# A change to a kernel

A Trainium2 kernel in raw Bass. Each change is traced through the code before it is run; then its result is given, and at the end why.

## The inputs

From the reference program:

~~~python
kernel_name = 'mk_flamingo_gated_d1_seqx_r4_0e168e'
~~~

The reference program's inputs, by name, type and shape:

~~~text
x: float32 [4, 1024, 256]
ctx_1024: float32 [4, 77, 256]
mask_BxS2_if1: int32 [4, 77]
g_xattn: float32 [1]
g_ffn: float32 [1]
L0_xattn_Wq: float32 [256, 256]
L0_xattn_Wk: float32 [256, 256]
L0_xattn_Wv: float32 [256, 256]
L0_xattn_Wo: float32 [256, 256]
L0_ffn_Wr: float32 [48, 256]
L0_ffn_W1: float32 [48, 4, 256, 256]
L0_ffn_b1: float32 [48, 4, 256]
L0_ffn_W2: float32 [48, 4, 256, 64]
L0_ffn_b2: float32 [48, 4, 64]
~~~

## The kernel

This version passes the check below. Parts that the changes do not touch are left out, as marked.

~~~python
from contextlib import ExitStack
import concourse.bass as bass
from concourse import mybir
F32 = mybir.dt.float32
BF16 = mybir.dt.bfloat16
I32 = mybir.dt.int32
U32 = mybir.dt.uint32
ALU = mybir.AluOpType
ACT = mybir.ActivationFunctionType
AX = mybir.AxisListType
one = bass.ds
P = 128
B, N, D = 4, 1024, 256
NK = 77
H, DK = 16, 16
DV = DK + 1
E, S, M, KO = 48, 4, 256, 64
KC = D // P
TOK = B * N
NT = TOK // P
CAP = int(1.5 * TOK / E)
EPS = 1e-5
HH = H // KC
FLAT = HH * NK
BANKS = ((0, 5), (5, 10), (10, 16))
CH = 124
NCH = -(-FLAT // CH)
# ... lines 28 to 35 stand in the diff
MASKED = -1e30
TAKEN = -3e38
GROUPS = ((0, 4), (4, 8), (8, 10))
PIECES = (((0, 5),), ((5, 8), (8, 10)), ((10, 16),))
# ... lines 40 to 47 stand in the diff
V_CTX = V_BIAS + B + KC
V_KEYS = V_CTX + HH
V_VALUES = V_KEYS + 2 * B
# ... lines 51 to 59 stand in the diff
    return a, n, a // NK, (a + n - 1) // NK - a // NK + 1
def there(k, lag):
    return not isinstance(k, int) or 0 <= k - lag < NT
def past(t, back):
    return not isinstance(t, int) or t >= back
def apart(eng, s, value):
# ... lines 66 to 71 stand in the diff
    out_rows = out.rearrange("b n d -> (b n) d")
    with ExitStack() as ctx:
        def sb(name, shape, dt=F32):
            return ctx.enter_context(nc.sbuf_tensor(name, shape, dt))
        score_ps = ctx.enter_context(nc.psum_tensor("score_ps", [P, 4, 512], F32))
        bank = [ctx.enter_context(nc.psum_tensor(f"bank{i}", [P, 512], F32)) for i in range(4)]
# ... lines 78 to 87 stand in the diff
        xg_in = [ctx.enter_context(nc.semaphore(f"xg_in{i}")) for i in range(4)]
        xall = sb("xall", [P, NT, D])
        wq, wk, wv, wo = (sb(n, [P, KC, D]) for n in ("wq", "wk", "wv", "wo"))
        kblk = sb("kblk", [P, B * KC, FLAT])
# ... lines 92 to 97 left out
        ident = sb("ident", [P, P])
        ident16 = sb("ident16", [P, P], BF16)
        head_of = sb("head_of", [P, HH])
        minus_half = sb("minus_half", [P, 1])
        gate_in = sb("gate_in", [P, 2])
        filler = sb("filler", [1, 4])
        gate = sb("gate", [P, 2])
        xn = sb("xn", [P, 2, D])
        xT = sb("xT", [P, 2, KC, P])
        qT = sb("qT", [P, 2, KC, P])
        prob = sb("prob", [P, 2, H * NK])
        probT = sb("probT", [P, 2, KC * NCH, P])
# ... lines 110 to 116 left out
        after = B * D + KC * B * NK
# ... lines 118 to 120 left out
        top = sb("top", [P, 2, H])
        den = sb("den", [P, 2, H])
        o_sb = sb("o_sb", [P, 2, D])
# ... lines 124 to 137 stand in the diff
        slot_of = sb("slot_of", [P, E], U32)
        pick = sb("pick", [P, W], U32)
        meta = sb("meta", [P, W, 2])
# ... lines 141 to 160 stand in the diff
        pv_psum, lg_psum = score_ps[:, 3, 0:H * DV], score_ps[:, 3, H * DV:H * DV + P]
        h_psum = [score_ps[:, 2 * v:2 * v + 2, :].rearrange("p a (m t) -> p (a m) t", t=P) for v in range(2)]
        def block_ps(q):
            c, i = divmod(q, NCH)
            _, n, _, nh = chunk(i)
# ... lines 166 to 172 left out
        def _(sp):
            def load_x(b, u):
                sp.dma_start(xpairs[:, 4 * b:4 * b + 4, u, :],
                             x[b, u * HALF:(u + 1) * HALF, :].rearrange("(j p) d -> p j d", p=P)
                             ).then_inc(x_in[2 * b + u], 16)
            def load_weights(e, i):
                sp.dma_start(w1[i][:], W1[one(e, 1)][0].rearrange("s (p c) m -> p s c m", c=KC)).then_inc(w_in[i], 16)
                sp.dma_start(w2[i][:], W2[one(e, 1)][0].rearrange("s (p c) k -> p s c k", c=2)).then_inc(w_in[i], 16)
                sp.dma_start(b2r[i][:], b2[one(e, 1)].rearrange("a s k -> a (s k)").broadcast_to([P, D])
                             ).then_inc(w_in[i], 16)
            def store_normed(b, j, u):
                sp.wait_ge(s["x2_ready"], 8 * b + 2 * j + u + 1)
                sp.dma_start(normed[one((8 * b + j + 4 * u) * P, P)], x2[:, u, :]).then_inc(x2_stored[u], 16)
            sp.dma_start(ctx_sb, ctx_in.rearrange("b k d -> k b d")).then_inc(s["ctx_in"], 16)
# ... lines 187 to 193 stand in the diff
            with sp.Fori(0, B) as b:
                with sp.Fori(0, 4) as j:
                    store_normed(b, j, 0)
                    store_normed(b, j, 1)
                for u in range(2):
                    sp.dma_start(out[one(b, 1)][0][u * HALF:(u + 1) * HALF].rearrange("(j p) d -> p j d", p=P),
                                 xpairs[:, one(4 * b, 4), u, :]).then_inc(s["out_stored"], 16)
# ... lines 201 to 205 left out
            sp.wait_ge(s["out_stored"], 16 * 2 * B)
        @block.gpsimd
        def _(pool):
            made = [0]
            def make(ins):
                made[0] += 1
                ins.then_inc(s["consts"], 1)
                pool.wait_ge(s["consts"], made[0])
            def affine(t, compare, fill, base, pattern, channel):
                make(pool.affine_select(out=t, in_=t, compare_op=compare, fill=fill, base=base, pattern=pattern,
                                        channel_multiplier=channel))
# ... lines 217 to 220 left out
            make(pool.memset(head_of[:], 1.0))
            affine(head_of[:], ALU.is_ge, 0.0, 0, [[-DK, HH]], 1)
# ... lines 223 to 229 stand in the diff
            for b in range(B):
# ... lines 231 to 273 stand in the diff
                pool.indirect_dma_start(meta[:, i, :], None, table,
                                        bass.IndirectOffsetOnAxis(ap=pick[:, i:i + 1], axis=0)
                                        ).then_inc(meta_in[i], 16)
            def gather_tokens(e, uses, i):
                pool.wait_ge(meta_in[i], apart(pool, s, 16 * uses + 16))
                if past(e, 4):
                    pool.wait_ge(s["xg_ps"], apart(pool, s, e - 3))
# ... lines 281 to 283 left out
            def scatter(e, i):
                pool.wait_ge(s["yo_ready"], apart(pool, s, e + 1))
                if past(e, 1):
                    pool.wait_ge(s["scattered"], apart(pool, s, 16 * e))
                pool.indirect_dma_start(out_rows, bass.IndirectOffsetOnAxis(ap=meta[:, i, 0:1].bitcast(U32), axis=0),
                                        yo[:, i % 2, :], None, compute_op=ALU.add).then_inc(s["scattered"], 16)
            def expert(it, i, last):
                e = W * it + i
                if not last or i + AHEAD < W:
                    gather_tokens(e + AHEAD, it + (i + AHEAD) // W, (i + AHEAD) % W)
                scatter(e, i)
# ... lines 295 to 308 stand in the diff
                for i in range(W):
# ... lines 310 to 312 left out
            pool.wait_ge(s["scattered"], 16 * E)
        @block.vector
        def _(dve):
            prep = [0]
            def link(ins):
                prep[0] += 1
                ins.then_inc(s["v_prep"], 1)
# ... lines 320 to 331 left out
            dve.wait_ge(s["consts"], C_HEADS)
# ... lines 333 to 344 left out
            for q in range(KC * NCH):
                _, n, _, nh = chunk(q % NCH)
                link(dve.tensor_copy(vblk[0:n, :, q, 0:nh * DV], block_ps(q)))
            dve.wait_ge(s["p_prep"], 5)
            link(dve.tensor_copy(wrT[:], bank[2][:, 0:KC * E].rearrange("p (c e) -> p c e", c=KC)))
            link(dve.tensor_copy(b1T[:].rearrange("p n c -> p c n"),
# ... lines 351 to 375 stand in the diff
                    dve.tensor_tensor(p[:, 0:H - 1, :].rearrange("p (q h) k -> p q h k", q=3), sc,
                                      top[:, v, 0:H - 1].rearrange("p (q h a) -> p q h a", q=3, a=1)
# ... lines 378 to 534 stand in the diff
                dve.wait_ge(s["xg_ps"], e + 1)
                dve.tensor_copy(xgT[:, v, :, :], bank[2][:, D * v:D * v + D].rearrange("p (c t) -> p c t", c=KC)
# ... lines 537 to 559 left out
        def _(act):
            for dst, src in ((mask_row, mask.rearrange("(a b) k -> a b k", a=1).broadcast_to([P, B, NK])),
# ... lines 562 to 566 left out
                act.dma_start(dst, src, allow_slow_non_contiguous=True).then_inc(s["small_in"], 16)
            act.preload_act_table(ACT.Exp)
            act.wait_ge(s["small_in"], 16 * 6)
            act.activation(gate[:], gate_in[:], ACT.Tanh).then_inc(s["a_prep"], 1)
            act.wait_ge(s["p_prep"], 2)
            act.wait_ge(s["consts"], C_HEADS)
            keys = kblk[:].rearrange("p (b c) (h k) -> p b c h k", c=KC, h=HH)
# ... lines 574 to 579 stand in the diff
                    act.activation(dst[:, v, :, :], src.rearrange("p (c t) -> p c t", c=KC), ACT.Copy, scale=scale
                                   ).then_inc(s[done], 1)
                def probs_out(g):
                    t, v = k - DLAG, (u + DLAG) % 2
                    q0, q1 = GROUPS[g]
# ... lines 585 to 590 stand in the diff
                    probs_out(0)
                    probs_out(1)
                if there(k, TLAG):
                    turn_out(k - TLAG, (u + TLAG) % 2, "q_ps", q_psum, qT, "q_sb", DK ** -0.5)
                if there(k, DLAG):
                    probs_out(2)
                if there(k, OLAG):
                    turn_out(k - OLAG, (u + OLAG) % 2, "oT_ps", ot_ps, oT, "oT_sb")
                if there(k, GLAG):
                    turn_out(k - GLAG, (u + GLAG) % 2, "x2T_ps", xt_ps, x2T, "x2T_sb")
                if there(k, SLAG):
# ... lines 602 to 612 stand in the diff
            for k in range(2 * FIRST_PAIR):
                step(k, k % 2)
            with act.Fori(FIRST_PAIR, LAST_PAIR) as n:
                for u in range(2):
# ... lines 617 to 630 stand in the diff
                for m in range(NM):
                    act.wait_ge(s["h_ps"], 2 * e + m // 4 + 1)
                    if m == 0 and past(e, 2):
                        act.wait_ge(s["y2_ps"], e - 1)
                    act.activation(hT[:, i % 2, m, :], h_psum[i % 2][:, m, :], ACT.Gelu,
                                   bias=b1T[:].rearrange("p n c -> p (n c)")[:, one(NM * e + m, 1)]
                                   ).then_inc(s["h_act"], 1)
            for i in range(W):
                expert(0, i)
# ... lines 640 to 646 stand in the diff
            pe.wait_ge(s["consts"], C_SHIFTED)
# ... lines 648 to 666 left out
            for q in range(KC * NCH):
                a, n, h0, nh = chunk(q % NCH)
                for h in range(nh):
                    at = CH - (NK * (h0 + h) - a)
# ... lines 671 to 682 left out
            pe.wait_ge(s["consts"], C_ALL)
            def turn(dst, src, v, done):
                for c in range(KC):
                    mm = pe.transpose(dst[:, c * P:(c + 1) * P], src[:, v, c * P:(c + 1) * P], ident[:])
                mm.then_inc(s[done], 1)
            def turn_probs(k, u, g):
# ... lines 689 to 696 left out
                for q in range(q0, q1):
                    a, n, _, _ = chunk(q % NCH)
# ... lines 699 to 701 left out
            def step(k, u):
                if there(k, SLAG):
# ... lines 704 to 708 left out
                    for q, pieces in enumerate(PIECES):
                        first, n = BANKS[q][0], (BANKS[q][1] - BANKS[q][0]) * NK
# ... lines 711 to 719 left out
                if there(k, TLAG):
                    t, v = k - TLAG, (u + TLAG) % 2
                    pe.wait_ge(s["xn_ready"], t + 1)
                    if there(k, GLAG + 1):
                        pe.wait_ge(s["x2T_sb"], k - GLAG)
# ... lines 725 to 744 left out
                if there(k, DLAG):
# ... lines 746 to 749 left out
                    if there(k, GLAG + 1):
                        pe.wait_ge(s["lg_sb"], k - GLAG)
                    for q in range(KC * NCH):
                        _, n, h0, nh = chunk(q % NCH)
# ... lines 754 to 758 left out
                if there(k, GLAG):
                    t, v = k - GLAG, (u + GLAG) % 2
                    pe.wait_ge(s["x2_ready"], t + 1)
# ... lines 762 to 770 left out
                if there(k, GLAG):
                    t, v = k - GLAG, (u + GLAG) % 2
                    pe.wait_ge(s["x2T_sb"], t + 1)
                    if past(t, 1):
                        pe.wait_ge(s["lg_sb"], t)
                    if there(k, DLAG):
                        pe.wait_ge(s["o_ready"], k - DLAG + 1)
# ... lines 778 to 783 left out
            with pe.Fori(FIRST_PAIR, LAST_PAIR) as n:
                for u in range(2):
                    step(2 * n + u, u)
# ... lines 787 to 793 stand in the diff
                    pe.wait_ge(s["xg_sb"], e - 1)
                for c in range(KC):
                    mm = pe.transpose(bank[2][:, D * (i % 2) + c * P:D * (i % 2) + (c + 1) * P], xg[i % 4][:, c::2],
# ... lines 797 to 855 left out
~~~

## The check

Each version is built for the chip and then run in the instruction-level simulator with its race detector on. The run must end, and the outputs must be finite and agree with the reference within bounds. A version can fail by a data race, a semaphore race, a deadlock, NaN or inf, wrong values, a read of memory that it has not written, or a refusal by the build. The simulator fills memory that was never written with NaN and refuses most reads of bytes that still belong to an earlier tile. The race detector takes semaphore waits and drains, with what follows from them, as order. Queue order serves between TensorE's matmuls and transposes, except in the row-tile case below; on another engine it does not order a compute instruction's write after an earlier compute instruction's read, whatever the distance. It also counts as data races, when nothing orders them, two engines on one PSUM bank and 32-partition quadrant, reads included; two matmuls from different row tiles of one tiling mode into one bank and quadrant; and two Pool instructions in which different Q7 cores both read or both write the same 16 partitions, the cores being counted from each operand's start partition. A wait on an engine's compute instruction covers its earlier compute instructions. Most reads of SBUF or PSUM bytes last written under another tensor's name are refused, padding included.

## Change 1, to the kernel above

~~~diff
--- before.py
+++ after.py
@@ -28,8 +28,15 @@
 HALF = N // 2
 G2 = 64
 LP = G2 + E
+LT = 4
+GT = LT // 2
+NG = NT // LT
+NL = 2 * NG
+GB = NG // B
+SORT = CAP.bit_length() - 1
 ROUNDS = CAP // 8
-NL = 2 * B
+RS = ROUNDS // LT
+STEPS = NG * LT
 W = 8
 LOOPS = E // W
 NM = S * 2
@@ -40,8 +47,7 @@
 WIDE = 5
 TLAG, SLAG, DLAG, OLAG, GLAG = 1, 2, 3, 4, 5
 FIRST_PAIR, LAST_PAIR = 4, NT // 2
-PICK = 14
-LAST_STEP = PICK + (B - 1) * 8
+PICK = GLAG + LT
 META = 6
 AHEAD = 3
 V_BIAS = 3
@@ -51,9 +57,10 @@
 V_BLOCKS = V_VALUES + KC * NCH
 V_PARAMS = V_BLOCKS + 2
 C_IDENT, C_SHIFTED, C_HEADS, C_ALL = 2, 4, 7, 14
+C_MERGE = C_ALL + 15
 A_GATE = 1
 A_KEYS = A_GATE + HH
-MERGE_MAX, MERGE_PLACE, MERGE_TABLE = 38, 70, 74
+MERGE_LIM, MERGE_PLACE, MERGE_SUM = 21, 49, 52
 def chunk(i):
     a = CH * i
     n = min(CH, FLAT - a)
@@ -66,6 +73,10 @@
     value = value if isinstance(value, int) else eng.to_reg(value)
     eng.wait_ge(s["ready"], 1)
     return value
+def sort_stage(dve, a, b, n, w):
+    av, bv = (t[:, 0:n * CAP].rearrange("p (m t w) -> p m t w", t=2, w=w) for t in (a, b))
+    return (dve.tensor_tensor(bv[:, :, 0, :], av[:, :, 0, :], av[:, :, 1, :], ALU.max),
+            dve.tensor_tensor(bv[:, :, 1, :], av[:, :, 0, :], av[:, :, 1, :], ALU.min))
 def build(nc, x, ctx_in, mask, g_xattn, g_ffn, Wq, Wk, Wv, Wo, Wr, W1, b1, W2, b2, out):
     normed = nc.dram_tensor("normed", [TOK, D], F32, kind="Internal").ap()
     table = nc.dram_tensor("table", [E * NL * CAP, 2], F32, kind="Internal").ap()
@@ -78,10 +89,10 @@
         names = """ready ctx_in wts_in small_in consts v_prep a_prep p_prep
             stat1 aggr1 var1 rstd1 xn_ready xT_ps xT_sb q_ps q_sb s_ps top_done s_sub p_exp pt_ps pt_sb pv_ps den_done
             o_ready oT_ps oT_sb y_ps x1_ready stat2 aggr2 var2 rstd2 x2_ready x2T_ps x2T_sb lg_ps lg_sb
-            work_ready eight places taken filed out_stored merge exp_done turn table_stored slots_ready
+            eight places taken filed out_stored premerge ids_done merge exp_done turn table_stored slots_ready
             picked xg_ps xg_sb h_ps h_act y2_ps yb_done yo_ready scattered""".split()
         s = {n: ctx.enter_context(nc.semaphore(n)) for n in names}
-        x_in = [ctx.enter_context(nc.semaphore(f"x_in{i}")) for i in range(NL)]
+        x_in = [ctx.enter_context(nc.semaphore(f"x_in{i}")) for i in range(2 * B)]
         x2_stored = [ctx.enter_context(nc.semaphore(f"x2_stored{i}")) for i in range(2)]
         w_in = [ctx.enter_context(nc.semaphore(f"w_in{i}")) for i in range(W)]
         meta_in = [ctx.enter_context(nc.semaphore(f"meta_in{i}")) for i in range(W)]
@@ -124,14 +135,14 @@
         oT = sb("oT", [P, 2, KC, P])
         x2 = sb("x2", [P, 2, D])
         x2T = sb("x2T", [P, 2, KC, P])
-        ln1 = [sb(f"ln1_{n}", [P, 2, w]) for n, w in (("st", 6), ("mv", 2), ("var", 1), ("rstd", 1))]
-        ln2 = [sb(f"ln2_{n}", [P, 2, w]) for n, w in (("st", 6), ("mv", 2), ("var", 1), ("rstd", 1))]
-        logit = sb("logit", [LP, HALF])
-        work = sb("work", [LP, HALF])
-        m8 = sb("m8", [LP, 2, 8])
-        i8 = sb("i8", [LP, 2, 8], U32)
-        lval = sb("lval", [LP, B * ROUNDS, 8])
-        lidx = sb("lidx", [LP, B * ROUNDS, 8], U32)
+        ln1 = [sb(f"ln1_{n}", [P, 2, w]) for n, w in (("st", 6), ("mv", 2), ("var", 1), ("rstd", 2))]
+        ln2 = [sb(f"ln2_{n}", [P, 2, w]) for n, w in (("st", 6), ("mv", 2), ("var", 1), ("rstd", 2))]
+        logit = sb("logit", [LP, GB * GT * P])
+        m8 = sb("m8", [LP, 2, RS, 8])
+        i8 = sb("i8", [LP, 2, RS, 8], U32)
+        lval = sb("lval", [LP, NG, CAP])
+        lidx = sb("lidx", [LP, NG, CAP], BF16)
+        lval_by_step, lidx_by_step = (a[:].rearrange("p g (s w) -> p (g s) w", s=LT) for a in (lval, lidx))
         w1 = [sb(f"w1_{i}", [P, S, KC, M]) for i in range(W)]
         w2 = [sb(f"w2_{i}", [P, S, 2, KO]) for i in range(W)]
         b2r = [sb(f"b2r_{i}", [P, D]) for i in range(W)]
@@ -141,20 +152,34 @@
         hT = probT[:, :, 0:NM, :]
         xg = [xn[:, 0, :], xn[:, 1, :]] + [qT[:, a].rearrange("p c t -> p (c t)") for a in range(2)]
         xgT, yb, yo = xT, o_sb, x2
-        listbase_i = sb("listbase_i", [E, NL], I32)
-        listbase = sb("listbase", [E, NL])
-        slot_i = lval[0:E].rearrange("p r w -> p (r w)")[:, 0:CAP].bitcast(I32)
-        slot_f = sb("slot_f", [E, CAP])
-        row_i = sb("row_i", [E, 1], I32)
-        row_f = sb("row_f", [E, 1])
-        small = sb("small", [E, 16, NL])
-        free = kblk[0:E].rearrange("p a f -> p (a f)")
-        vals8, ids, flags = (free[:, i * NL * CAP:(i + 1) * NL * CAP].rearrange("p (l c) -> p l c", l=NL)
-                             for i in range(3))
-        sort_a, sort_b = (free[:, 3 * NL * CAP + i * 4 * CAP:3 * NL * CAP + (i + 1) * 4 * CAP] for i in range(2))
-        expo = free[:, 4 * NL * CAP:4 * NL * CAP + CAP]
-        tab = prob[0:E].rearrange("p a f -> p (a f)")[:, 0:NL * CAP * 2].rearrange("p (l c w) -> p l c w", l=NL, w=2)
-        best_of, place_of = sort_a[:, 0:CAP], sort_b[:, 0:CAP]
+        listbase_i = sb("listbase_i", [LP, NG], I32)
+        listbase = sb("listbase", [LP, NG])
+        slot_i = lval[:, 0, :].bitcast(I32)
+        base_i = lval[:, 1, :].bitcast(I32)
+        slot_f = sb("slot_f", [LP, CAP])
+        base_f = sb("base_f", [LP, CAP])
+        both = sb("both", [LP, E])
+        lim = sb("lim", [LP, 2])
+        wz = sb("wz", [LP, 2])
+        counts = sb("counts", [LP, 2, NG])
+        cuts = sb("cuts", [LP, 2, NG])
+        cnt = sb("cnt", [E, 2, NL])
+        cut = sb("cut", [E, 2, NL])
+        run = sb("run", [E, 4, NG + NL])
+        small = sb("small", [E, 3, NL])
+        need, avail, eq = small[:, 0, 0:1], small[:, 1, :], small[:, 2, :]
+        free = kblk[0:LP].rearrange("p a f -> p (a f)")
+        at = [0]
+        def take(n):
+            at[0] += n
+            return free[:, at[0] - n:at[0]]
+        above, at_least, vexp = (take(NG * CAP).rearrange("p (l c) -> p l c", l=NG) for _ in range(3))
+        ahead_a, ahead_b = take(3 * CAP), take(3 * CAP)
+        sort_a, sort_b = take(CAP), take(CAP)
+        lower, expo, place = take(CAP)[0:E], take(CAP)[0:E], take(CAP)
+        best = sort_a[0:E]
+        ids_f = probT[0:LP].rearrange("p a q t -> p (a q t)")[:, 0:NG * CAP].rearrange("p (l c) -> p l c", l=NG)
+        tab = prob[0:LP].rearrange("p a f -> p (a f)")[:, 0:NG * CAP * 2].rearrange("p (l c w) -> p l c w", l=NG, w=2)
         xpairs = xall[:].rearrange("p (n u) d -> p n u d", u=2)
         xt_ps, q_psum = bank[2][:, 0:D], bank[2][:, D:2 * D]
         ot_ps, y_psum = bank[3][:, 0:D], bank[3][:, D:2 * D]
@@ -187,7 +212,7 @@
             load_x(0, 0)
             for dst, src in ((wk, Wk), (wv, Wv), (wq, Wq), (wo, Wo)):
                 sp.dma_start(dst[:], src.rearrange("(k p) n -> p k n", p=P)).then_inc(s["wts_in"], 16)
-            for i in range(1, NL):
+            for i in range(1, 2 * B):
                 load_x(i // 2, i % 2)
             for i in range(W):
                 load_weights(i, i)
@@ -223,7 +248,7 @@
             affine(head_of[:], ALU.is_ge, 0.0, DK - 1, [[DK, HH]], -1)
             make(pool.memset(minus_half[:], -0.5))
             make(pool.memset(logit[:], 0.0))
-            for i, (n, by) in enumerate((("filed", 4), ("taken", 1), ("work_ready", 1), ("ready", 1))):
+            for i, (n, by) in enumerate((("filed", 4), ("taken", ROUNDS + 1), ("ready", 1))):
                 pool.memset(filler[:, i:i + 1], 0.0).then_inc(s[n], by)
             make(pool.tensor_copy(ident16[:], ident[:]))
             pool.wait_ge(s["v_prep"], V_BIAS)
@@ -231,43 +256,58 @@
                 make(pool.affine_select(out=bias_tab[:, 2 * b, :], in_=row_bias[:, b, :], compare_op=ALU.is_ge,
                                         fill=MASKED, base=0, pattern=[[-1, NK]], channel_multiplier=1))
             assert made[0] == C_ALL
-            make(pool.iota(listbase_i[:], pattern=[[HALF, NL]], base=0, channel_multiplier=0))
+            make(pool.iota(listbase_i[:], pattern=[[N, B], [GT * P, GB]], base=0, channel_multiplier=0))
+            make(pool.iota(listbase_i[G2:LP], pattern=[[N, B], [GT * P, GB]], base=HALF, channel_multiplier=0))
             make(pool.iota(slot_i, pattern=[[1, CAP]], base=0, channel_multiplier=0))
-            make(pool.iota(row_i[:], pattern=[[0, 1]], base=0, channel_multiplier=NL * CAP))
+            make(pool.memset(base_f[:], 0.0))
+            make(pool.iota(base_i, pattern=[[1, CAP]], base=0, channel_multiplier=NL * CAP))
             make(pool.tensor_copy(listbase[:], listbase_i[:]))
             make(pool.tensor_copy(slot_f[:], slot_i))
-            make(pool.tensor_copy(row_f[:], row_i[:]))
+            make(pool.tensor_copy(base_f[0:E], base_i[0:E]))
+            for t in (both, lim, counts, cuts, run):
+                make(pool.memset(t[:], 0.0))
+            make(pool.tensor_copy(both[0:E], ident[0:E, 0:E]))
+            make(pool.tensor_copy(both[G2:LP], ident[0:E, 0:E]))
+            assert made[0] == C_MERGE
             def rstd(t, u, ln, ready, mid, done):
                 _, mv, var, to = ln
                 pool.wait_ge(s[ready], apart(pool, s, t + 1))
                 pool.tensor_scalar(var[:, u, :], mv[:, u, 1:2], EPS, None, ALU.add).then_inc(s[mid], 1)
-                pool.wait_ge(s[mid], t + 1)
-                pool.tensor_tensor(to[:, u, :], var[:, u, :], minus_half[:], ALU.pow).then_inc(s[done], 1)
-            def file(r, rr):
-                pool.wait_ge(s["places"], r + 1)
-                pool.tensor_copy(lval[:, one(r, 1), :], m8[:, rr:rr + 1, :]).then_inc(s["filed"], 1)
-                pool.tensor_copy(lidx[:, one(r, 1), :], i8[:, rr:rr + 1, :]).then_inc(s["filed"], 1)
-            def step(k, u, picking):
+                pool.wait_ge(s[mid], 2 * t + 1)
+                pool.tensor_tensor(to[:, u, 0:1], var[:, u, :], minus_half[:], ALU.pow).then_inc(s[mid], 1)
+                pool.wait_ge(s[mid], apart(pool, s, 2 * t + 2))
+                pool.tensor_scalar(to[:, u, 1:2], mv[:, u, 0:1], to[:, u, 0:1], -1.0, ALU.mult, ALU.mult
+                                   ).then_inc(s[done], 1)
+            def file(q, v):
+                pool.wait_ge(s["places"], RS * q + RS)
+                pool.tensor_copy(lval_by_step[:, one(q, 1), :], m8[:, v:v + 1].rearrange("p a r w -> p a (r w)")
+                                 ).then_inc(s["filed"], 1)
+                pool.tensor_copy(lidx_by_step[:, one(q, 1), :], i8[:, v:v + 1].rearrange("p a r w -> p a (r w)")
+                                 ).then_inc(s["filed"], 1)
+            def step(k, u):
                 if there(k, 0):
                     rstd(k, u, ln1, "aggr1", "var1", "rstd1")
+                if past(k, PICK + 1):
+                    file(k - PICK - 1, (u + PICK + 1) % 2)
                 if there(k, OLAG):
                     rstd(k - OLAG, (u + OLAG) % 2, ln2, "aggr2", "var2", "rstd2")
-                if picking:
-                    for rr in range(2):
-                        file(2 * (k - PICK) + rr, rr)
-            for k in range(2 * FIRST_PAIR):
-                step(k, k % 2, False)
-            with pool.Fori(FIRST_PAIR, PICK // 2) as n:
+            for k in range(PICK + 1):
+                step(k, k % 2)
+            with pool.Fori((PICK + 1) // 2, LAST_PAIR) as n:
                 for u in range(2):
-                    step(2 * n + u, u, False)
-            with pool.Fori(PICK // 2, LAST_PAIR) as n:
-                for u in range(2):
-                    step(2 * n + u, u, True)
-            for k in range(NT, LAST_STEP):
-                step(k, k % 2, True)
-            with pool.Fori((B - 1) * ROUNDS // 2, B * ROUNDS // 2) as n:
-                for rr in range(2):
-                    file(2 * n + rr, rr)
+                    step(2 * n + u, u)
+            for k in range(NT, NT + GLAG):
+                step(k, k % 2)
+            q = NT + GLAG - PICK - 1
+            file(q, q % 2)
+            assert q + 1 == STEPS - LT
+            for q in range(STEPS - LT, STEPS):
+                file(q, q % 2)
+            pool.wait_ge(s["filed"], 2 * STEPS + 4)
+            pool.tensor_tensor(ids_f, lidx[:], listbase[:].rearrange("p (l a) -> p l a", a=1)
+                               .broadcast_to([LP, NG, CAP]), ALU.add).then_inc(s["ids_done"], 1)
+            pool.wait_ge(s["ids_done"], 1)
+            pool.tensor_copy(tab[:, :, :, 0].bitcast(U32), ids_f).then_inc(s["ids_done"], 1)
             def gather_meta(e, i):
                 pool.tensor_copy(pick[:, i:i + 1], slot_of[:, one(e, 1)]).then_inc(s["picked"], 1)
                 pool.wait_ge(s["picked"], apart(pool, s, e + 1))
@@ -295,14 +335,16 @@
                 if not last or i + META < W:
                     gather_meta(e + META, (i + META) % W)
             pool.wait_ge(s["slots_ready"], 1)
-            pool.wait_ge(s["table_stored"], 16)
+            pool.wait_ge(s["table_stored"], 32)
             for u in range(2):
                 pool.wait_ge(x2_stored[u], 16 * NT // 2)
             pool.wait_ge(s["out_stored"], 16 * 2 * B)
-            for e in range(META):
+            for e in range(AHEAD):
                 gather_meta(e, e)
             for e in range(AHEAD):
                 gather_tokens(e, 0, e)
+            for e in range(AHEAD, META):
+                gather_meta(e, e)
             for i in range(W):
                 expert(0, i, False)
             with pool.Fori(1, LOOPS - 1) as it:
@@ -351,25 +393,36 @@
                                  bank[3][:, 0:2 * E * S].rearrange("p (c n) -> p c n", c=2)))
             assert prep[0] == V_PARAMS
             dve.wait_ge(s["a_prep"], A_GATE)
-            def stats(t, u, ln, stat, aggr):
-                st, mv, _, _ = ln
-                dve.bn_stats(st[:, u, :], xall[:, one(t, 1), :]).then_inc(s[stat], 1)
-                dve.wait_ge(s[stat], apart(dve, s, t + 1))
-                dve.bn_aggr(mv[:, u, :], st[:, u, :]).then_inc(s[aggr], 1)
-            def normalise(t, u, ln, to, rstd, done):
-                dve.wait_ge(s[rstd], t + 1)
-                dve.tensor_scalar(to[:, u:u + 1, :], xall[:, one(t, 1), :], ln[1][:, u, 0:1], ln[3][:, u, :],
-                                  ALU.subtract, ALU.mult).then_inc(s[done], 1)
-            def step(k, u, picking):
+            def logits_of(q):
+                return logit[:, one(q // LT % GB * (GT * P), GT * P)]
+            def most_of(q, v, rr):
+                r = RS * q + rr
+                dve.wait_ge(s["taken"], apart(dve, s, r + ROUNDS + 1))
+                if rr == 0:
+                    dve.wait_ge(s["lg_sb"], apart(dve, s, q // LT * LT + LT))
+                    dve.wait_ge(s["filed"], apart(dve, s, 2 * q + 2))
+                dve.max(m8[:, v, rr, :], logits_of(q)).then_inc(s["eight"], 1)
+            def places_of(q, v, rr):
+                dve.wait_ge(s["eight"], apart(dve, s, RS * q + rr + 1))
+                dve.max_index(i8[:, v, rr, :], m8[:, v, rr, :], logits_of(q)).then_inc(s["places"], 1)
+            def take_out(q, v, rr):
+                dve.wait_ge(s["places"], apart(dve, s, RS * q + rr + 1))
+                dve.match_replace(logits_of(q), m8[:, v, rr, :], logits_of(q), TAKEN).then_inc(s["taken"], 1)
+            def step(k, u):
+                q, vq = k - PICK, (u + PICK) % 2
+                picking = past(k, PICK)
+                t, v = k - SLAG, (u + SLAG) % 2
                 if there(k, SLAG):
-                    t, v = k - SLAG, (u + SLAG) % 2
                     sc = score_ps[:, 0:3, 0:WIDE * NK].rearrange("p q (h k) -> p q h k", h=WIDE)
                     last = score_ps[:, 2:3, WIDE * NK:(WIDE + 1) * NK]
                     p = prob[:, v, :].rearrange("p (h k) -> p h k", k=NK)
                     dve.wait_ge(s["s_ps"], t + 1)
+                    dve.tensor_reduce(top[:, v, H - 1:H], last, AX.X, ALU.max).then_inc(s["top_done"], 1)
                     dve.tensor_reduce(top[:, v, 0:H - 1].rearrange("p (q h) -> p q h", q=3), sc, AX.X, ALU.max
                                       ).then_inc(s["top_done"], 1)
-                    dve.tensor_reduce(top[:, v, H - 1:H], last, AX.X, ALU.max).then_inc(s["top_done"], 1)
+                if picking:
+                    most_of(q, vq, 0)
+                if there(k, SLAG):
                     dve.wait_ge(s["top_done"], 2 * t + 2)
                     if past(t, 2):
                         dve.wait_ge(s["pt_ps"], 3 * (t - 1))
@@ -378,157 +431,158 @@
                                       .broadcast_to([P, 3, WIDE, NK]), ALU.subtract).then_inc(s["s_sub"], 1)
                     dve.tensor_tensor(p[:, H - 1:H, :], last, top[:, v:v + 1, H - 1:H].broadcast_to([P, 1, NK]),
                                       ALU.subtract).then_inc(s["s_sub"], 1)
+                if picking:
+                    places_of(q, vq, 0)
                 if there(k, 0):
                     if isinstance(k, int) and k < 2:
                         dve.wait_ge(x_in[k], 16)
-                    stats(k, u, ln1, "stat1", "aggr1")
+                    dve.bn_stats(ln1[0][:, u, :], xall[:, one(k, 1), :]).then_inc(s["stat1"], 1)
+                if picking:
+                    take_out(q, vq, 0)
+                if there(k, 0):
+                    dve.wait_ge(s["stat1"], apart(dve, s, k + 1))
+                    dve.bn_aggr(ln1[1][:, u, :], ln1[0][:, u, :]).then_inc(s["aggr1"], 1)
+                if picking:
+                    for rr in (1, 2):
+                        most_of(q, vq, rr)
+                        places_of(q, vq, rr)
+                        take_out(q, vq, rr)
+                    most_of(q, vq, 3)
+                t, v = k - DLAG, (u + DLAG) % 2
                 if there(k, DLAG):
-                    t, v = k - DLAG, (u + DLAG) % 2
                     pv = pv_psum.rearrange("p (h d) -> p h d", d=DV)
                     inverse = den[:, v, :].rearrange("p (h a) -> p h a", a=1)
                     dve.wait_ge(s["pv_ps"], t + 1)
                     dve.reciprocal(inverse, pv[:, :, DK:DV]).then_inc(s["den_done"], 1)
+                if picking:
+                    places_of(q, vq, 3)
+                if there(k, DLAG):
                     dve.wait_ge(s["den_done"], t + 1)
                     if past(t, 2):
                         dve.wait_ge(s["oT_ps"], t - 1)
                     dve.tensor_tensor(o_sb[:, v, :].rearrange("p (h d) -> p h d", d=DK), pv[:, :, 0:DK],
                                       inverse.broadcast_to([P, H, DK]), ALU.mult).then_inc(s["o_ready"], 1)
+                t, v = k - OLAG, (u + OLAG) % 2
                 if there(k, OLAG):
-                    t, v = k - OLAG, (u + OLAG) % 2
                     dve.wait_ge(s["y_ps"], t + 1)
                     dve.scalar_tensor_tensor(out=xall[:, one(t, 1), :], in0=y_psum.rearrange("p (a d) -> p a d", a=1),
                                              scalar=gate[:, 0:1], in1=xall[:, one(t, 1), :], op0=ALU.mult,
                                              op1=ALU.add).then_inc(s["x1_ready"], 1)
+                if picking:
+                    take_out(q, vq, 3)
+                if there(k, OLAG):
                     dve.wait_ge(s["x1_ready"], apart(dve, s, t + 1))
-                    stats(t, v, ln2, "stat2", "aggr2")
-                if there(k, 0):
-                    if past(k, 2):
-                        dve.wait_ge(s["xT_ps"], k - 1)
-                    normalise(k, u, ln1, xn, "rstd1", "xn_ready")
-                if there(k, OLAG):
-                    t, v = k - OLAG, (u + OLAG) % 2
-                    if past(t, 2):
-                        dve.wait_ge(s["x2T_ps"], t - 1)
-                        dve.wait_ge(x2_stored[v], 8 * (t - v))
-                    normalise(t, v, ln2, x2, "rstd2", "x2_ready")
-                if picking:
-                    for rr in range(2):
-                        pick_eight(2 * (k - PICK) + rr, rr)
-            def take_logits(b):
-                dve.wait_ge(s["lg_sb"], 8 * b + 8)
-                if past(b, 1):
-                    dve.wait_ge(s["taken"], ROUNDS * b + 1)
-                dve.tensor_copy(work[:], logit[:]).then_inc(s["work_ready"], 1)
-                dve.wait_ge(s["work_ready"], apart(dve, s, b + 2))
-            def pick_eight(r, rr):
-                if past(r, 1):
-                    dve.wait_ge(s["taken"], apart(dve, s, r + 1))
-                dve.wait_ge(s["filed"], apart(dve, s, 2 * r + 2))
-                dve.max(m8[:, rr, :], work[:]).then_inc(s["eight"], 1)
-                dve.wait_ge(s["eight"], apart(dve, s, r + 1))
-                dve.max_index(i8[:, rr, :], m8[:, rr, :], work[:]).then_inc(s["places"], 1)
-                dve.wait_ge(s["places"], apart(dve, s, r + 1))
-                dve.match_replace(work[:], m8[:, rr, :], work[:], TAKEN).then_inc(s["taken"], 1)
-            for k in range(2 * FIRST_PAIR):
-                step(k, k % 2, False)
-            for i in range(2, NL):
-                dve.wait_ge(x_in[i], 16)
-            with dve.Fori(FIRST_PAIR, PICK // 2) as n:
+                    dve.bn_stats(ln2[0][:, v, :], xall[:, one(t, 1), :]).then_inc(s["stat2"], 1)
+                    dve.wait_ge(s["stat2"], apart(dve, s, t + 1))
+                    dve.bn_aggr(ln2[1][:, v, :], ln2[0][:, v, :]).then_inc(s["aggr2"], 1)
+            for k in range(PICK + 1):
+                if k == 2:
+                    for i in range(2, 2 * B):
+                        dve.wait_ge(x_in[i], 16)
+                step(k, k % 2)
+            with dve.Fori((PICK + 1) // 2, LAST_PAIR) as n:
                 for u in range(2):
-                    step(2 * n + u, u, False)
-            with dve.Fori(0, 2) as b:
-                take_logits(b)
-                with dve.Fori(0, 4) as j:
-                    for u in range(2):
-                        step(8 * b + 2 * j + PICK + u, u, True)
-            take_logits(2)
-            for k in range(PICK + 16, LAST_STEP):
-                step(k, k % 2, True)
-            take_logits(3)
-            with dve.Fori((B - 1) * ROUNDS // 2, B * ROUNDS // 2) as n:
-                for rr in range(2):
-                    pick_eight(2 * n + rr, rr)
+                    step(2 * n + u, u)
+            for k in range(NT, NT + GLAG):
+                step(k, k % 2)
+            ordered = [0]
+            def order_some(i):
+                level, stage = divmod(i, SORT + 1)
+                if i:
+                    dve.wait_ge(s["premerge"], ordered[0])
+                a, b = (ahead_a, ahead_b) if stage % 2 else (ahead_b, ahead_a)
+                n = (3, 2, 1)[level]
+                if stage:
+                    ins = sort_stage(dve, a, b, n, CAP >> stage)
+                elif level == 0:
+                    ins = (dve.tensor_tensor(b[:].rearrange("p (n c) -> p n c", n=n), lval[:, 0:6:2, :],
+                                             lval[:, 1:6:2, ::-1], ALU.max),)
+                else:
+                    ins = (dve.tensor_tensor(b[:, 0:CAP], a[:, 0:CAP], a[:, CAP:2 * CAP][:, ::-1], ALU.max),)
+                    if level == 1:
+                        ins += (dve.tensor_tensor(b[:, CAP:2 * CAP], a[:, 2 * CAP:3 * CAP], lval[:, 6, ::-1],
+                                                  ALU.max),)
+                for one_of in ins:
+                    one_of.then_inc(s["premerge"], 1)
+                ordered[0] += len(ins)
+            dve.wait_ge(s["filed"], 2 * (STEPS - LT) + 4)
+            for r in range(ROUNDS):
+                q, rr = STEPS - LT + r // RS, r % RS
+                most_of(q, q % 2, rr)
+                if 2 * r < 3 * (SORT + 1):
+                    order_some(2 * r)
+                places_of(q, q % 2, rr)
+                if 2 * r < 3 * (SORT + 1):
+                    order_some(2 * r + 1)
+                take_out(q, q % 2, rr)
             merged = [0]
-            def then(ins):
+            def then(ins, more=False):
                 merged[0] += 1
                 ins.then_inc(s["merge"], 1)
-                dve.wait_ge(s["merge"], merged[0])
-            dve.wait_ge(s["filed"], 2 * B * ROUNDS + 4)
-            dve.wait_ge(s["consts"], C_ALL + 6)
-            listed = vals8[:]
-            for g in range(2):
-                lv = lval[G2 * g:G2 * g + E].rearrange("p (b r) w -> p b (r w)", b=B)
-                li = lidx[G2 * g:G2 * g + E].rearrange("p (b r) w -> p b (r w)", b=B)
-                then(dve.tensor_copy(listed[:, g::2, :], lv))
-                then(dve.tensor_copy(ids[:, g::2, :], li))
-            A_, B_ = sort_a[:], sort_b[:]
-            def sort(n):
-                a, b = A_, B_
-                w = CAP // 2
-                while w:
-                    av = a[:, 0:n * CAP].rearrange("p (m t w) -> p m t w", t=2, w=w)
-                    bv = b[:, 0:n * CAP].rearrange("p (m t w) -> p m t w", t=2, w=w)
-                    dve.tensor_tensor(bv[:, :, 0, :], av[:, :, 0, :], av[:, :, 1, :], ALU.max).then_inc(s["merge"], 1)
-                    merged[0] += 1
-                    then(dve.tensor_tensor(bv[:, :, 1, :], av[:, :, 0, :], av[:, :, 1, :], ALU.min))
+                if not more:
+                    dve.wait_ge(s["merge"], merged[0])
+            dve.wait_ge(s["premerge"], ordered[0])
+            dve.wait_ge(s["filed"], 2 * STEPS + 4)
+            dve.wait_ge(s["consts"], C_MERGE)
+            then(dve.tensor_tensor(sort_a, ahead_b[:, 0:CAP], lval[:, NG - 1, ::-1], ALU.max))
+            for stage in range(SORT):
+                larger, smaller = sort_stage(dve, *((sort_b, sort_a) if stage % 2 else (sort_a, sort_b)), 1,
+                                             CAP >> stage + 1)
+                then(larger, True)
+                then(smaller)
+            then(dve.tensor_copy(lower, sort_b[G2:LP]))
+            then(dve.tensor_tensor(best, sort_b[0:E], lower[:, ::-1], ALU.max))
+            then(dve.tensor_reduce(lim[0:E, 0:1], best, AX.X, ALU.min), True)
+            then(dve.tensor_reduce(lim[0:E, 1:2], best, AX.X, ALU.max))
+            then(dve.tensor_scalar(lim[0:E, 1:2], lim[0:E, 1:2], -1.0, None, ALU.mult))
+            then(dve.tensor_copy(lim[G2:LP], lim[0:E]))
+            assert merged[0] == MERGE_LIM, merged[0]
+            then(dve.tensor_scalar(above, lval[:], lim[:, 0:1], None, ALU.is_gt), True)
+            then(dve.tensor_scalar(at_least, lval[:], lim[:, 0:1], None, ALU.is_ge))
+            then(dve.tensor_reduce(counts[:, 0, :], above, AX.X, ALU.add), True)
+            then(dve.tensor_reduce(counts[:, 1, :], at_least, AX.X, ALU.add))
+            def by_list(t, half):
+                return t[:].rearrange("p k (b u h) -> p k b u h", b=B, u=2)[:, :, :, half, :]
+            def of_half(t, half):
+                return t[G2 * half:G2 * half + E].rearrange("p k (b h) -> p k b h", b=B)
+            for half in range(2):
+                then(dve.tensor_copy(by_list(cnt, half), of_half(counts, half)), half == 0)
+            gt, ge = cnt[:, 0, :], cnt[:, 1, :]
+            def sums(a, b, to):
+                w = 1
+                while w < NL:
+                    if 2 * w == NL:
+                        dst = to
+                    else:
+                        dst = run[:, b, NG:]
+                    then(dve.tensor_tensor(dst, run[:, a, NG:], run[:, a, NG - w:NG + NL - w], ALU.add))
                     a, b = b, a
-                    w //= 2
-                return a, b
-            def halve(to, lists):
-                n = lists.shape[1] // 2
-                then(dve.tensor_tensor(to[:, 0:n * CAP].rearrange("p (n c) -> p n c", n=n), lists[:, 0::2, :],
-                                       lists[:, 1::2, ::-1], ALU.max))
-            halve(A_, listed)
-            a, b = sort(4)
-            halve(b, a[:, 0:4 * CAP].rearrange("p (n c) -> p n c", n=4))
-            A_, B_ = b, a
-            a, b = sort(2)
-            halve(b, a[:, 0:2 * CAP].rearrange("p (n c) -> p n c", n=2))
-            best, place = best_of, place_of
-            least, most, nmost, need, zsum, wz = (small[:, 12 + i // NL, i % NL:i % NL + 1] for i in range(6))
-            gt, ge, eq, before, avail, take, upto, rest = (small[:, i, :] for i in range(8))
-            then(dve.tensor_reduce(least, best, AX.X, ALU.min))
-            then(dve.tensor_reduce(most, listed[:, :, 0], AX.X, ALU.max))
-            then(dve.tensor_scalar(nmost, most, -1.0, None, ALU.mult))
-            assert merged[0] == MERGE_MAX or print("MERGE_MAX", merged[0]) is None
-            for to, op in ((gt, ALU.is_gt), (ge, ALU.is_ge)):
-                then(dve.tensor_scalar(flags[:], listed, least, None, op))
-                then(dve.tensor_reduce(to, flags[:], AX.X, ALU.add))
-            then(dve.tensor_tensor(eq, ge, gt, ALU.subtract))
+                    w *= 2
+            then(dve.tensor_tensor(run[:, 0, NG + 1:], ge[:, 0:NL - 1], gt[:, 0:NL - 1], ALU.subtract), True)
+            then(dve.tensor_tensor(eq, ge, gt, ALU.subtract), True)
             then(dve.tensor_reduce(need, gt, AX.X, ALU.add))
-            then(dve.tensor_scalar(need, need, -1.0, float(CAP), ALU.mult, ALU.add))
-            def prefix(to, of, inclusive):
-                if inclusive:
-                    then(dve.tensor_copy(to[:, 0:1], of[:, 0:1]))
-                else:
-                    then(dve.memset(to[:, 0:1], 0.0))
-                for i in range(1, NL):
-                    then(dve.tensor_tensor(to[:, i:i + 1], to[:, i - 1:i], of[:, i - 1 + inclusive:i + inclusive],
-                                           ALU.add))
-            prefix(before, eq, 0)
-            then(dve.tensor_scalar(avail, before, -1.0, need, ALU.mult, ALU.add))
-            then(dve.tensor_scalar(avail, avail, 0.0, None, ALU.max))
-            then(dve.tensor_tensor(take, avail, eq, ALU.min))
-            then(dve.tensor_tensor(take, take, gt, ALU.add))
-            prefix(upto, take, 1)
-            then(dve.tensor_scalar(rest, take, -1.0, float(CAP), ALU.mult, ALU.add))
-            fl = flags[:, 0:NL - 1, :]
-            then(dve.tensor_tensor(fl, slot_f[:].rearrange("p (a c) -> p a c", a=1).broadcast_to([E, NL - 1, CAP]),
-                                   upto[:, 0:NL - 1].rearrange("p (l a) -> p l a", a=1).broadcast_to([E, NL - 1, CAP]),
-                                   ALU.is_ge))
-            then(dve.tensor_tensor(fl, fl, rest[:, 0:NL - 1].rearrange("p (l a) -> p l a", a=1)
-                                   .broadcast_to([E, NL - 1, CAP]), ALU.mult))
-            then(dve.tensor_reduce(place, fl.rearrange("p l c -> p c l"), AX.X, ALU.add))
-            then(dve.scalar_tensor_tensor(out=place, in0=place, scalar=row_f[:, 0:1], in1=slot_f[:], op0=ALU.add,
-                                          op1=ALU.add))
-            assert merged[0] == MERGE_PLACE or print("MERGE_PLACE", merged[0]) is None
-            then(dve.tensor_tensor(tab[:, :, :, 0].bitcast(U32), ids[:],
-                                   listbase[:].rearrange("p (l a) -> p l a", a=1).broadcast_to([E, NL, CAP]), ALU.add))
-            dve.wait_ge(s["exp_done"], 2)
-            then(dve.reciprocal(wz, zsum))
-            then(dve.tensor_tensor(wz, wz, gate[0:E, 1:2], ALU.mult))
-            then(dve.tensor_scalar(tab[:, :, :, 1], listed, wz, None, ALU.mult))
-            assert merged[0] == MERGE_TABLE or print("MERGE_TABLE", merged[0]) is None
+            then(dve.tensor_scalar(need, need, -1.0, float(CAP), ALU.mult, ALU.add), True)
+            sums(0, 1, avail)
+            then(dve.tensor_scalar(avail, avail, -1.0, need, ALU.mult, ALU.add))
+            then(dve.scalar_tensor_tensor(out=avail, in0=avail, scalar=0.0, in1=eq, op0=ALU.max, op1=ALU.min))
+            then(dve.tensor_tensor(run[:, 2, NG:], avail, gt, ALU.add))
+            then(dve.tensor_scalar(cut[:, 1, :], run[:, 2, NG:], -1.0, float(CAP), ALU.mult, ALU.add), True)
+            sums(2, 3, cut[:, 0, :])
+            for half in range(2):
+                then(dve.tensor_copy(of_half(cuts, half), by_list(cut, half)), half == 0)
+            upto, rest = (cuts[:, i, :].rearrange("p (l a) -> p l a", a=1).broadcast_to([LP, NG, CAP])
+                          for i in range(2))
+            then(dve.tensor_tensor(above, slot_f[:].rearrange("p (a c) -> p a c", a=1).broadcast_to([LP, NG, CAP]),
+                                   upto, ALU.is_ge))
+            then(dve.tensor_tensor(above, above, rest, ALU.mult))
+            then(dve.tensor_reduce(place, above.rearrange("p l c -> p c l"), AX.X, ALU.add))
+            then(dve.tensor_tensor(place, place, base_f[:], ALU.add))
+            assert merged[0] == MERGE_PLACE, merged[0]
+            dve.wait_ge(s["exp_done"], 1)
+            then(dve.reciprocal(wz[0:E, 0:1], wz[0:E, 1:2]))
+            then(dve.tensor_tensor(wz[0:E, 0:1], wz[0:E, 0:1], gate[0:E, 1:2], ALU.mult))
+            then(dve.tensor_copy(wz[G2:LP, 0:1], wz[0:E, 0:1]))
+            assert merged[0] == MERGE_SUM, merged[0]
             dve.wait_ge(s["turn"], 1)
             dve.tensor_copy(slot_of[:], bank[0][:, 0:E]).then_inc(s["slots_ready"], 1)
             def turned(e, v):
@@ -574,6 +628,10 @@
             for h in range(HH):
                 act.activation(keys[:, :, 1, h, :], score_ps[:, 3, 0:B * NK].rearrange("p (b k) -> p b k", b=B),
                                ACT.Copy, scale=head_of[:, h:h + 1]).then_inc(s["a_prep"], 1)
+            def normalise(t, u, ln, to, rstd, done):
+                act.wait_ge(s[rstd], t + 1)
+                act.activation(to[:, u:u + 1, :], xall[:, one(t, 1), :], ACT.Identity, bias=ln[3][:, u, 1:2],
+                               scale=ln[3][:, u, 0:1]).then_inc(s[done], 1)
             def step(k, u):
                 def turn_out(t, v, ready, src, dst, done, scale=1.0):
                     act.wait_ge(s[ready], t + 1)
@@ -585,6 +643,12 @@
                     act.wait_ge(s["pt_ps"], 3 * t + g + 1)
                     act.activation(probT[0:CH, v, q0:q1, :], bank[g % 2][0:CH, 0:P * (q1 - q0)]
                                    .rearrange("p (q t) -> p q t", t=P), ACT.Copy).then_inc(s["pt_sb"], 1)
+                if there(k, GLAG):
+                    t, v = k - GLAG, (u + GLAG) % 2
+                    if past(t, 2):
+                        act.wait_ge(s["x2T_ps"], t - 1)
+                        act.wait_ge(x2_stored[v], 8 * (t - v))
+                    normalise(t, v, ln2, x2, "rstd2", "x2_ready")
                 if there(k, TLAG):
                     turn_out(k - TLAG, (u + TLAG) % 2, "xT_ps", xt_ps, xT, "xT_sb")
                 if there(k, DLAG):
@@ -602,11 +666,15 @@
                     t, v = k - SLAG, (u + SLAG) % 2
                     act.wait_ge(s["s_sub"], 2 * t + 2)
                     act.activation(prob[:, v, :], prob[:, v, :], ACT.Exp).then_inc(s["p_exp"], 1)
+                if there(k, 0):
+                    if past(k, 2):
+                        act.wait_ge(s["xT_ps"], k - 1)
+                    normalise(k, u, ln1, xn, "rstd1", "xn_ready")
                 if there(k, GLAG):
                     t, v = k - GLAG, (u + GLAG) % 2
                     act.wait_ge(s["lg_ps"], t + 1)
                     if past(t, 8):
-                        act.wait_ge(s["work_ready"], t // 8 + 1)
+                        act.wait_ge(s["taken"], t // LT * ROUNDS + 1)
                     j = t // 2 % 4
                     act.activation(logit[G2 * v:G2 * v + E, one(j * P, P)], lg_psum[G2 * v:G2 * v + E, :], ACT.Copy
                                    ).then_inc(s["lg_sb"], 1)
@@ -617,14 +685,18 @@
                     step(2 * n + u, u)
             for k in range(NT, NT + GLAG):
                 step(k, k % 2)
-            act.wait_ge(s["merge"], MERGE_MAX)
-            nmost, zsum = small[:, 12, 2:3], small[:, 12, 4:5]
-            act.activation(expo[:], best_of, ACT.Exp, bias=nmost, accum_out=zsum).then_inc(s["exp_done"], 1)
-            act.wait_ge(s["merge"], MERGE_PLACE)
-            act.activation(vals8[:], vals8[:], ACT.Exp, bias=nmost).then_inc(s["exp_done"], 1)
-            act.wait_ge(s["merge"], MERGE_TABLE)
-            act.dma_start(table.rearrange("(e c) w -> e c w", e=E), tab[:].rearrange("p l c w -> p (l c) w")
-                          ).then_inc(s["table_stored"], 16)
+            act.wait_ge(s["merge"], MERGE_LIM)
+            act.activation(expo, best, ACT.Exp, bias=lim[0:E, 1:2], accum_out=wz[0:E, 1:2]).then_inc(s["exp_done"], 1)
+            act.activation(vexp, lval[:], ACT.Exp, bias=lim[:, 1:2]).then_inc(s["exp_done"], 1)
+            act.wait_ge(s["exp_done"], 2)
+            act.wait_ge(s["merge"], MERGE_SUM)
+            act.activation(tab[:, :, :, 1], vexp, ACT.Copy, scale=wz[:, 0:1]).then_inc(s["exp_done"], 1)
+            act.wait_ge(s["ids_done"], 2)
+            act.wait_ge(s["exp_done"], 3)
+            rows = table.rearrange("(e b u c) w -> u e b (c w)", e=E, b=B, u=2)
+            for half in range(2):
+                act.dma_start(rows[half], tab[G2 * half:G2 * half + E].rearrange("p (b h) c w -> p b (h c w)", b=B)
+                              ).then_inc(s["table_stored"], 16)
             act.preload_act_table(ACT.Gelu)
             def expert(it, i):
                 e = W * it + i
@@ -640,7 +712,7 @@
             with act.Fori(1, LOOPS) as it:
                 for i in range(W):
                     expert(it, i)
-            act.wait_ge(s["table_stored"], 16)
+            act.wait_ge(s["table_stored"], 32)
         @block.tensor
         def _(pe):
             pe.wait_ge(s["ctx_in"], 16)
@@ -787,7 +859,7 @@
             for k in range(NT, NT + GLAG):
                 step(k, k % 2)
             pe.wait_ge(s["merge"], MERGE_PLACE)
-            pe.transpose(bank[0][:, 0:E], place_of, ident[0:E, 0:E]).then_inc(s["turn"], 1)
+            pe.matmul(bank[0][:, 0:E], place, both[:], start=True, stop=True).then_inc(s["turn"], 1)
             def turn_tokens(e, uses, i):
                 pe.wait_ge(xg_in[i % 4], 16 * uses + 16)
                 if past(e, 2):
~~~

### Trace

1. Hunks in order.
 - Constants: NG=8, NL=16, GB=2, SORT=7, RS=4, STEPS=32, PICK=9, C_MERGE=C_ALL+15, MERGE_LIM=21, MERGE_PLACE=49, MERGE_SUM=52.
 - `sort_stage` is new. Semaphore `work_ready` goes; `premerge` and `ids_done` come.
 - Tensors: `rstd` gets two columns, `work` goes, `m8`/`i8` hold four rounds, `lval`/`lidx` are per group. New are `base_f, both, lim, wz, counts, cuts, cnt, cut, run`; scratch lies in `kblk`, `probT` and `prob` over 112 partitions.
 - SP: loop bound only. Pool: init counts, constants, three-op `rstd`, `file` per step, token ids, gather order.
 - Vector: picking is interleaved, partial merge is early, final merge is rewritten. Scalar: does the normalising, the exps, the scaling into `tab` and two table DMAs. Tensor: the turn becomes a matmul with `both`.

2. Is `taken` consistent? Pool starts it at 17. `most_of` waits r+17 with r rounds taken, so r=0 passes. Scalar overwrites half g%2 of `logit` after `t // LT * ROUNDS + 1`: t=8 gives 33 = 17+16, exactly group 0 removed. In the loop t=3 gives 1 and t=4 gives 17, both met by the start value. The `ready` wait in `apart` puts Pool's increment ahead of the vector ones. Consistent.

3. Can picking deadlock? Vector step k handles q=k-9; for q=0 it needs lg_sb 4, tile 3, made in Scalar step 8. For t=8, Scalar step 13 needs q=3, done in vector step 12. `filed` wait 2q+2 with start 4 means files 0..q-2; Pool files q-2 in step k-1. The tail files 27 after the steps, then 28..31, and `assert q + 1 == STEPS - LT` gives 28. No cycle.

4. Does moving `normalise` to Scalar leave `rstd` open to an overwrite? Pool rewrites slot u for tile t+2 after aggr1(t+2). Vector step t+2 first waits `s_ps` t+1, which needs xT(t) and hence xn_ready(t). For ln2, y_ps(t+2) is in PE step t+6, after step t+5 waited `x2_ready` t+1. The same chains cover `mv` and `st`. Pool's own `mid` waits 2t+1 and 2t+2 match two increments a tile. `xn` is guarded by `xT_ps` k-1, and `x2` by `x2T_ps` and `x2_stored`; for t=3, v=1 the latter is 16, one store.

5. Indices. Tile t goes to half t%2 and columns (t//2%4)·128, so group g has columns (g%2)·256 to +255. In-group indices up to 255 fit BF16 exactly. `listbase` is N·b+256·(g%2), plus 512 in the second half. These agree with the token layout.

6. Early merge: `filed` 60 means groups 0 to 6 are filed, and `order_some` reads `lval` 0..6 only. Each level has stages 0..7, so 24 calls fit in r<12; stage 7 lands in `ahead_b`, which the next level reads. Every stage waits for `premerge`. The final sort ends on `sort_b` (stage 6, even), as read. Scratch in `kblk`: 3072+768+256+384=4480 of 4928 elements.

7. Counts of `merge`: 1+14+1+1+2+1+1=21, then 49 after `place`, then 52; all asserts hold. Unwaited pairs (`more`) are independent: `need` against the first sum, `cut[:, 1, :]` against the first sum over `run[:, 2]`. Pool's `make` calls number 8+5+2=15, which agrees with C_MERGE.

8. Shapes of the table: `rows[half]` is e, b, 512 and the `tab` side is p, b, 2·128·2=512. The list order (b u h) agrees with `by_list`. The turn matmul has K=112, M=128, N=48; `both` rows 48..63 are zero and `place` there is finite, as `cuts` is cleared.

9. Who writes rows 48..63 of each new 112-partition tensor? `lval` and `lidx` are filed on all rows. `logit` rows 48..63 were cleared by `make(pool.memset(logit[:], 0.0))` and later hold -3e38, both finite. `listbase_i` is first filled over all rows. `both, lim, counts, cuts, run` are cleared in `for t in (both, lim, counts, cuts, run)`. `wz` is not in that list.

10. Writers of `wz`: `accum_out=wz[0:E, 1:2]`, `reciprocal(wz[0:E, 0:1], ...)`, the multiply on `wz[0:E, 0:1]`, and `tensor_copy(wz[G2:LP, 0:1], wz[0:E, 0:1])`. They cover partitions 0..47 and 64..111. Could an omitted line write rows 48..63? The name is newly allocated here, and lines left out of the diff are unchanged; the old `wz` was a view local to the vector block. No writer exists.

11. Reader: `act.activation(tab[:, :, :, 1], vexp, ACT.Copy, scale=wz[:, 0:1])`. `tab` is `prob[0:LP]` and `vexp` has 112 partitions, so the scale is read on all 112. The Trainium skill's ScalarE page describes a pointer operand as one value per partition, so rows 48..63 take part. The check fills those bytes with NaN. The DMAs take `tab[0:48]` and `tab[64:112]` only, so outputs would stay right if the read were tolerated. The read itself is of memory never written, on every schedule.

12. Remaining places. `ids_f` in `probT` and `tab` in `prob` are written after the last places, past pv_ps(31). Scalar's later `hT` writes follow `ids_done` 2. `tab` columns 0 and 1 are disjoint bytes. `table_stored` 32 equals two DMAs. `base_f` is cleared, then rows 0..47 are filled. Nothing else stands out.

13. Weighing: ordering, counts and indices close. The one finding is `wz[48:64, 0:1]`, read by the scaling activation with no writer. It is certain on every schedule; the doubt is whether it is reported as the unwritten read, as NaN on the way, or let through because those rows never reach an output. The forecast is the unwritten read.

Verdict before the run: it reads memory that it has not written, or goes out of bounds (chance of passing: 32 in 100).

### Result

The version read memory that it had not written, or went out of bounds.

~~~text
RuntimeError: Attempt to read data for sbuf tensor wz (id: 82) accessed memory that's partially uninitialized
~~~

## Trying a fix

Steps 9 to 11 already found this fault. The message names `wz` as partially uninitialized: rows 48 to 63, read through `scale=wz[:, 0:1]`, have no writer. Clearing `wz` in Pool's list supplies them; the extra `make` raises `C_MERGE` to `C_ALL + 16`.

~~~diff
--- before.py
+++ after.py
@@ -58,5 +58,5 @@
 V_PARAMS = V_BLOCKS + 2
 C_IDENT, C_SHIFTED, C_HEADS, C_ALL = 2, 4, 7, 14
-C_MERGE = C_ALL + 15
+C_MERGE = C_ALL + 16
 A_GATE = 1
 A_KEYS = A_GATE + HH
@@ -265,5 +265,5 @@
             make(pool.tensor_copy(slot_f[:], slot_i))
             make(pool.tensor_copy(base_f[0:E], base_i[0:E]))
-            for t in (both, lim, counts, cuts, run):
+            for t in (both, lim, counts, cuts, run, wz):
                 make(pool.memset(t[:], 0.0))
             make(pool.tensor_copy(both[0:E], ident[0:E, 0:E]))
~~~

The clear gives all 112 rows a finite value. Vector waits for `C_MERGE` before the increments that lead Scalar to `MERGE_LIM`, so the clear comes before every other access of `wz`. The count of `make` calls becomes 8+6+2=16 and agrees with the assert; no space is added. The remaining risk is a later fault in the new merge, the table stores or the expert phase that this read hid. Chance of passing: 77 in 100.

The patched version passed the check.

The run confirms that, with `wz` cleared over its 112 partitions, the check finds no further fault on the schedule it ran; the patched version was not run on a chip. The patch cures the fault: the scales of rows 48 to 63 are really written, as zero. The raised `C_MERGE` is needed, since the assert counts the new `make`. It adds one Pool operation and no new wait on another engine. The two edits depend on each other and were tested together.

## Why change 1 failed

The rule that decides the case is the check's own: most reads of memory that the version has not written fail it, that of a pointer scale among them, whether or not the bytes reach an output. Before the change, `wz` was a column of `small`, with E partitions, and the scaling into `tab` covered only those 48. It had no gap between two blocks of experts.

On a chip (not run) the code points to no harm. The ScalarE page makes a pointer scale one value per partition, so stale scales reach only `tab` rows 48 to 63. The two DMAs store `tab[G2 * half:G2 * half + E]`, rows 0 to 47 and 64 to 111.

The trace in hindsight. The trace's verdict was right. Steps 9 to 11 decided it, and they hold.

Step 6 is false in "Every stage waits for `premerge`": `if i:` exempts call 0. That call reads only `lval` groups 0 to 5, covered by the `filed` wait of 60, so its conclusion stands.

Step 4 leans on left-out Tensor lines for what `s_ps` and `y_ps` follow. The counts 21, 49, 52, 15 and 4480 of 4928 recount correctly; with the clear of `wz` in the patched version the 15 becomes 16.

The result settles step 13's doubt: the read was refused as uninitialized, although those rows never reach an output. The trace named no second fault, and the run of the patched version showed none.

To carry over. When a change widens an operation to a partition range with a gap between two used blocks, list for every operand, per-partition scalars included, who writes the gap rows before the first read.
